# A change to a kernel

A Trainium2 kernel in Tile for eight cores. Each change is traced through the code before it is run; then its result is given, and at the end why.

## The inputs

From the reference program:

~~~python
kernel_name = 'mk_flamingo_gated_d1_seqx_r4_44239e'
~~~

The reference program's inputs, by name, type and shape, before any split over the cores:

~~~text
x: bfloat16 [16, 128, 256]
ctx_1024: bfloat16 [16, 128, 256]
g_xattn: bfloat16 [1]
g_ffn: bfloat16 [1]
L0_ffn_router_w: bfloat16 [256, 8]
L0_ffn_w1: bfloat16 [8, 256, 1024]
L0_ffn_b1: bfloat16 [8, 1024]
L0_ffn_w2: bfloat16 [8, 1024, 256]
L0_ffn_b2: bfloat16 [8, 256]
~~~

## The kernel

This version passes the check below.

~~~python
import numpy as np
import ml_dtypes
import concourse.bass as bass
import concourse.tile as tile
from concourse import libnrt, mybir
BF = mybir.dt.bfloat16
F32 = mybir.dt.float32
U32 = mybir.dt.uint32
I32 = mybir.dt.int32
ACTF = mybir.ActivationFunctionType
ALU = mybir.AluOpType
P = 128
D = 256
S = 128
NB = 2
E = 8
H = 1024
HC = 8
C = 64
BIG = 256.0
EPS = 1e-5
CORES = ("core_a", "core_b", "hbm")
def input_shard_spec():
    return {"x": (CORES, None, None), "ctx_1024": (CORES, None, None)}
def _tables():
    heads, hd = 16, 16
    half = hd // 2
    gam = 1.0 - np.exp(np.linspace(np.log(1.0 / 32.0), np.log(1.0 / 512.0), heads))
    base = (np.arange(0, hd, 2, dtype=np.float64) + 0.4 * hd) / (1.4 * hd)
    pos = np.arange(S, dtype=np.float64)
    scale = base[None, :] ** (pos / 512.0)[:, None]
    inv = 1.0 / 10000.0 ** (np.arange(half, dtype=np.float64) / half)
    ang = pos[:, None] * inv[None, :]
    sgn = np.tile(np.array([-1.0, 1.0]), half)
    dec = gam[None, :] ** (pos - 64.0)[:, None]
    out = []
    for down in (True, False):
        sc = 1.0 / scale if down else scale
        dc = 1.0 / dec if down else dec
        cos = np.repeat(np.cos(ang) * sc, 2, axis=-1)
        sin = np.repeat(np.sin(ang) * sc, 2, axis=-1) * sgn[None, :]
        out.append((dc[:, :, None] * cos[:, None, :]).reshape(S, D))
        out.append((dc[:, :, None] * sin[:, None, :]).reshape(S, D))
    return out
def _bf(a):
    return np.ascontiguousarray(a.astype(np.float32)).astype(ml_dtypes.bfloat16)
def _pack(cols):
    off, pos, parts = {}, 0, []
    for k, v in cols.items():
        off[k] = (pos, v.shape[1])
        parts.append(v)
        pos += v.shape[1]
        if pos % 2:
            parts.append(np.zeros((P, 1)))
            pos += 1
    return np.concatenate(parts, axis=1), off
def _consts():
    p = np.arange(P)
    ml = p % 64
    a = {}
    a["ident"] = np.eye(P)
    ev = ((p // 16) % 2 == 0).astype(np.float64)[:, None]
    a["even"] = np.concatenate([ev, 1.0 - ev], axis=1)
    a["causal"] = (ml[:, None] <= np.arange(64)[None, :]).astype(np.float64)
    a["bdiag"] = (p[:, None] // 16 == p[None, :] // 16).astype(np.float64)
    b = {}
    b["tri"] = (p[:, None] < p[None, :]).astype(np.float64) - BIG * np.eye(P)
    b["iota8"] = np.tile(np.arange(E, dtype=np.float64)[None, :], (P, 1))
    return _pack(a), _pack(b)
def kernel(tc, ins, outs):
    nc = tc.nc
    (ca, offa), (cb, offb) = _consts()
    tabs = _tables()
    tk_dram = nc.inline_tensor(_bf(np.concatenate(tabs[0:2], axis=1)), name="rope_k")
    ca = np.concatenate([ca] + tabs[2:4], axis=1)
    ca_dram = nc.inline_tensor(_bf(ca), name="const_a")
    cb_dram = nc.inline_tensor(_bf(cb), name="const_b")
    with tc.sbuf_pool(name="sb", bufs=1) as sb:
        fin = [sb.tile([P, w], BF, name=f"fin{k}") for k, w in enumerate((D, P, P))]
        every = [sb.tile([P, 8, w], BF, name=f"every{k}") for k, w in enumerate((D, D))]
        rx = [sb.tile([P, 2, 8, C], BF, name=f"rx{b}") for b in range(NB)]
        yr = [[sb.tile([P, 8, C], BF, name=f"yr{b}{c}") for c in range(2)] for b in range(NB)]
        crx = sb.tile([1, 8, NB], F32, name="crx")
        shared = [t[:] for t in (*every, *rx, *yr[0], *yr[1], crx)]
        with tc.collective(replica_groups=[list(range(8))], shared_outs=shared, sems=13) as cc:
            with tc.manual_schedule():
                _compute(tc, cc, sb, ins, outs[0], fin, every, rx, yr, crx, offa, offb, ca, cb, tk_dram, ca_dram, cb_dram)
            _gather(tc, cc, outs[0], fin, every, 2)
def _gather(tc, cc, out, fin, every, k):
    nc = tc.nc
    sems = cc.sems[7:13]
    b, cs = ((0, slice(0, D)), (1, slice(0, P)), (1, slice(P, D)))[k]
    ov = out.rearrange("(r b) s d -> b s r d", r=8)[b]
    for arm in tc.SwitchCoreId([mybir.EngineType.Pool, mybir.EngineType.SP], n=256):
        me = arm.logical % 8
        phys = [libnrt.logical_to_physical_core_id(arm.logical - me + r, arm.node_id_4, trn_type="TRN2") for r in range(8)]
        assert phys[me] == arm.pa.phys
        mask = [libnrt.get_dma_mask_from_physical(p, phys[0]) for p in phys]
        full = max(bin(m).count("1") for m in mask)
        far = [int(bin(m).count("1") < full) for m in mask]
        if me == 0:
            if k == 1:
                continue
            for p in {b, k}:
                cs = slice(0, D) if k == 0 else slice(P * (p - 1), P * p)
                nc.sync.dma_start(out=ov[:, 0, cs], in_=fin[p][:])
            for f in (1, 0):
                rs_ = [r for r in range(1, 8) if far[r] == f]
                lo, hi = rs_[0], rs_[-1] + 1
                assert rs_ == list(range(lo, hi))
                for p in {b, k}:
                    cc.wait_inc(sems[2 * p + f], sum(bin(mask[r]).count("1") for r in rs_), acquire=[every[b][:, lo:hi, :]])
                nc.sync.dma_start(out=ov[:, lo:hi, :], in_=every[b][:, lo:hi, :])
        else:
            pa = libnrt.PhysicalAddress.from_phys(phys[0], node_id=arm.node_id_4)
            cc.remote_dma(every[b][:, me, cs], fin[k][:], remote_sem=sems[2 * k + far[me]], pid=pa.pnc, routing_id=pa.rid,
                          dma_engine_mask=mask[me])
def _compute(tc, cc, sb, ins, out, fin, every, rx, yr, crx, offa, offb, ca, cb, tk_dram, ca_dram, cb_dram):
    nc = tc.nc
    x, ctx = ins["x"], ins["ctx_1024"]
    xs = sb.tile([P, NB, D], BF, name="xs")
    nc.sync.dma_start(out=xs[:], in_=x.rearrange("b s d -> s b d"))
    tk = sb.tile([P, 2, D], BF, name="tk")
    nc.scalar.dma_start(out=tk[:], in_=tk_dram[:].rearrange("p (a d) -> p a d", a=2))
    gx = sb.tile([P, 2], BF, name="gx")
    cx = sb.tile([P, NB, D], BF, name="cx")
    nc.sync.dma_start(out=cx[:], in_=ctx.rearrange("b s d -> s b d"))
    nc.scalar.dma_start(out=gx[:, 0:1], in_=ins["g_xattn"].rearrange("(o n) -> o n", o=1).to_broadcast([P, 1]))
    cat = sb.tile([P, ca.shape[1]], BF, name="cat")
    tq = cat[:, ca.shape[1] - 2 * D:].rearrange("p (a d) -> p a d", a=2)
    nc.sync.dma_start(out=cat[:], in_=ca_dram[:])
    wr = sb.tile([P, 2, E], BF, name="wr")
    b1r = sb.tile([P, P], BF, name="b1r")
    cbt = sb.tile([P, cb.shape[1]], BF, name="cbt")
    nc.vector.memset(b1r[64:128, :], 0.0)
    nc.gpsimd.dma_start(out=wr[:], in_=ins["L0_ffn_router_w"].rearrange("(c p) e -> p c e", p=P))
    nc.gpsimd.dma_start(out=cbt[:], in_=cb_dram[:])
    nc.scalar.dma_start(out=gx[:, 1:2], in_=ins["g_ffn"].rearrange("(o n) -> o n", o=1).to_broadcast([P, 1]))
    nc.gpsimd.dma_start(out=b1r[0:64, :], in_=ins["L0_ffn_b1"].rearrange("e (c p) -> (e c) p", p=P))
    nc.gpsimd.dma_start(out=b1r[64:80, :], in_=ins["L0_ffn_b2"].rearrange("e (c p) -> (e c) p", p=P))
    mine_p = nc.gpsimd.partition_id()
    mine = nc.sync.partition_id()
    w1 = sb.tile([P, 2, H], BF, name="w1")
    w2 = sb.tile([P, HC, D], BF, name="w2")
    nc.sync.dma_start(out=w1[:], in_=ins["L0_ffn_w1"][bass.ds(mine, 1)].rearrange("o (c p) h -> p (o c) h", p=P))
    nc.sync.dma_start(out=w2[:], in_=ins["L0_ffn_w2"][bass.ds(mine, 1)].rearrange("o (c p) d -> p (o c) d", p=P))
    def cv(k):
        if k in offa:
            o, n = offa[k]
            return cat[:, o:o + n]
        o, n = offb[k]
        return cbt[:, o:o + n]
    nc.scalar.preload_act_table(ACTF.Gelu)
    ones = sb.tile([P, P], BF, name="ones")
    iotac = sb.tile([P, C], BF, name="iotac")
    dum = sb.tile([P, P], BF, name="dum")
    nc.vector.memset(dum[:], 0.0)
    mhalf = sb.tile([P, NB], F32, name="mhalf")
    nc.vector.memset(mhalf[:], -0.5)
    nc.vector.memset(ones[:], 1.0)
    hT = [sb.tile([P, HC, 8, C], BF, name=f"hT{b}") for b in range(NB)]
    yT = [[sb.tile([P, 8, C], BF, name=f"yT{b}{c}") for c in range(2)] for b in range(NB)]
    def spin(bank, n, w=512):
        for _ in range(n):
            nc.tensor.matmul(bank[:, 0:w], lhsT=dum[:], rhs=dum[:, 0:1].to_broadcast([P, w]), start=True, stop=True, skip_group_check=True)
    pe, act, dve = nc.tensor, nc.scalar, nc.vector
    k_reg = {}
    for eng in (pe, act, dve):
        k_reg[eng] = {v: eng.alloc_register(f"k{v}") for v in (1, 2, 4, 8, C)}
        for v, r in k_reg[eng].items():
            eng.reg_mov(r, v)
    tg = sb.tile([P, 2], F32, name="tg")
    nc.scalar.activation(tg[:, 0:1], gx[:, 0:1], ACTF.Tanh)
    bst = sb.tile([P, NB, 6], F32, name="bst")
    mv = sb.tile([P, NB, 2], F32, name="mv")
    rs = sb.tile([P, NB], F32, name="rs")
    ve = sb.tile([P, NB], F32, name="ve")
    rsg = sb.tile([P, NB], F32, name="rsg")
    for b in range(NB):
        nc.vector.bn_stats(bst[:, b, :], xs[:, b, :])
    for b in range(NB):
        nc.vector.bn_aggr(mv[:, b, :], bst[:, b, :])
    nc.vector.tensor_scalar(ve[:], mv[:, :, 1], EPS, None, ALU.add)
    nc.gpsimd.tensor_tensor(rs[:], ve[:], mhalf[:], ALU.pow)
    nc.gpsimd.tensor_tensor(rsg[:], rs[:], tg[:, 0:1].to_broadcast([P, NB]), ALU.mult)
    ev = sb.tile([P, 2], F32, name="ev")
    nc.gpsimd.tensor_copy(ev[:], cv("even"))
    nc.gpsimd.iota(iotac[:], pattern=[[1, C]], base=-int(BIG), channel_multiplier=0, allow_small_or_imprecise_dtypes=True)
    def pairs(ap):
        return ap.rearrange("p (i two) -> p i two", two=2)
    def rope(pr, src, tab, b):
        nc.vector.tensor_tensor(pr[b][:, 0, :], src, tab[:, 0, :], ALU.mult)
        nc.vector.tensor_tensor(pairs(pr[b][:, 1, :]), pairs(src)[:, :, ::-1], pairs(tab[:, 1, :]), ALU.mult)
    kp = [sb.tile([P, 2, D], BF, name=f"kp{b}") for b in range(NB)]
    qp = [sb.tile([P, 2, D], BF, name=f"qp{b}") for b in range(NB)]
    xc = [sb.tile([P, D], BF, name=f"xc{b}") for b in range(NB)]
    for b in range(NB):
        rope(kp, cx[:, b, :], tk, b)
    for b in range(NB):
        nc.vector.tensor_scalar(xc[b][:], xs[:, b, :], mv[:, b, 0:1], rsg[:, b:b + 1], ALU.subtract, ALU.mult)
    for b in range(NB):
        rope(qp, xc[b][:], tq, b)
    kT = sb.tile([P, 4, P], BF, name="kT")
    qT = [sb.tile([P, 2, 2, P], BF, name=f"qT{b}") for b in range(NB)]
    sm = [[sb.tile([P, 4, 64], BF, name=f"sm{b}{r}") for r in range(4)] for b in range(NB)]
    stt = sb.tile([P, 4, P], BF, name="stt")
    x1 = [sb.tile([P, D], BF, name=f"x1_{b}") for b in range(NB)]
    bst2 = sb.tile([P, NB, 6], F32, name="bst2")
    mv2 = sb.tile([P, NB, 2], F32, name="mv2")
    rs2 = sb.tile([P, NB], F32, name="rs2")
    ve2 = sb.tile([P, NB], F32, name="ve2")
    whl = sb.tile([P, 2, 2, E], BF, name="whl")
    with tc.psum_pool(name="psa", bufs=1) as psa:
        def bank(k, w=512):
            return psa.tile([P, w], F32, name=k, tag="s", bufs=4)
        o = [psa.tile([P, D], F32, name=f"o{b}", tag=f"o{b}") for b in range(NB)]
        def tp(k, shape, nm, dt=F32):
            return psa.tile(shape, dt, name=nm, tag=f"tp{k}")
        def turn(dst, pr, c):
            cs = slice(c * P, (c + 1) * P)
            nc.tensor.matmul(dst, lhsT=pr[:, 0, cs], rhs=cv("ident"), start=True, stop=False)
            nc.tensor.matmul(dst, lhsT=pr[:, 1, cs], rhs=cv("ident"), start=False, stop=True)
        spin(bank("wet"), 8)
        tpk = psa.tile([P, 4, P], F32, name="tpk", tag="s", bufs=4)
        for b in range(NB):
            for c in range(2):
                turn(tpk[:, 2 * b + c, :], kp[b], c)
        nc.scalar.copy(kT[:], tpk[:])
        st = psa.tile([P, 4, P], F32, name="st", tag="s", bufs=4)
        for b in range(NB):
            for c in range(2):
                cs = slice(c * P, (c + 1) * P)
                nc.tensor.matmul(st[:, 2 * b + c, :], lhsT=kp[b][0:64, 0, cs], rhs=cx[0:64, b, cs], start=True, stop=False)
                nc.tensor.matmul(st[:, 2 * b + c, :], lhsT=kp[b][0:64, 1, cs], rhs=cx[0:64, b, cs], start=False, stop=True)
        nc.vector.tensor_tensor(stt[:], st[:], cv("bdiag").unsqueeze(1).to_broadcast([P, 4, P]), ALU.mult)
        tpq = [tp(b, [P, 2, P], f"tpq{b}") for b in range(NB)]
        for b in range(NB):
            for c in range(2):
                turn(tpq[b][:, c, :], qp[b], c)
        for b in range(NB):
            nc.tensor.matmul(o[b][:], lhsT=cv("ident"), rhs=xs[:, b, :], start=True, stop=False, skip_group_check=True)
        wm = psa.tile([P, E], F32, name="wm", tag="s", bufs=4)
        for c in range(2):
            nc.tensor.matmul(wm[:], lhsT=ones, rhs=wr[:, c, :], start=(c == 0), stop=(c == 1))
        for par in range(2):
            nc.scalar.activation(qT[0][:, :, par, :], tpq[0][:], ACTF.Copy, scale=ev[:, par:par + 1])
        nc.vector.tensor_scalar(qT[1][:, :, 1, :], tpq[1][:], ev[:, 1:2], None, ALU.mult)
        nc.scalar.activation(qT[1][:, :, 0, :], tpq[1][:], ACTF.Copy, scale=ev[:, 0:1])
        for b in range(NB):
            for c in range(2):
                nc.gpsimd.memset(yT[b][c][:], 0.0)
        b1T = sb.tile([P, P], F32, name="b1T")
        wmm = sb.tile([P, E], F32, name="wmm")
        wcf = sb.tile([P, 2, E], F32, name="wcf")
        nc.scalar.activation(wmm[:], wm[:], ACTF.Copy, scale=1.0 / D)
        nc.scalar.activation(tg[:, 1:2], gx[:, 1:2], ACTF.Tanh)
        spin(bank("wet"), 4)
        sps = [[None] * 4 for _ in range(NB)]
        def score(b, r):
            if b == 1 and r < 2:
                sps[b][r] = tp(r, [P, 4, 64], f"sps{b}{r}")
            else:
                sps[b][r] = psa.tile([P, 4, 64], F32, name=f"sps{b}{r}", tag="s", bufs=4)
            for c in range(2):
                for blk in range(2):
                    nc.tensor.matmul(
                        sps[b][r][64 * blk:64 * blk + 64, 2 * c:2 * c + 2, :],
                        lhsT=kT[32 * r:32 * r + 32, 2 * b + c, 64 * blk:64 * blk + 64],
                        rhs=qT[b][32 * r:32 * r + 32, c, :, 64 * blk:64 * blk + 64],
                        start=True, stop=True)
        def past(b):
            for c in range(2):
                for par in range(2):
                    nc.tensor.matmul(o[b][64:128, c * P:(c + 1) * P], lhsT=qT[b][:, c, par, 64:128], rhs=stt[:, 2 * b + c, :],
                                     start=False, stop=False, skip_group_check=True)
        for r in range(4):
            score(0, r)
        for r in range(2):
            score(1, r)
        past(0)
        past(1)
        for r in range(2, 4):
            score(1, r)
        cau = cv("causal").unsqueeze(1).to_broadcast([P, 4, 64])
        for b, r in ((0, 1), (0, 2), (1, 0), (1, 1), (1, 2)):
            nc.scalar.copy(sm[b][r][:], sps[b][r][:])
        for b, r in ((0, 0), (0, 3)):
            nc.vector.tensor_tensor(sm[b][r][:], sps[b][r][:], cau, ALU.mult)
        nc.gpsimd.tensor_tensor(sm[0][1][:], sm[0][1][:], cau, ALU.mult)
        nc.vector.tensor_tensor(sm[0][2][:], sm[0][2][:], cau, ALU.mult)
        nc.vector.tensor_tensor(sm[1][0][:], sm[1][0][:], cau, ALU.mult)
        nc.vector.tensor_tensor(sm[1][3][:], sps[1][3][:], cau, ALU.mult)
        nc.gpsimd.tensor_tensor(sm[1][1][:, 0:2, :], sm[1][1][:, 0:2, :], cau[:, 0:2, :], ALU.mult)
        nc.vector.tensor_tensor(sm[1][2][:], sm[1][2][:], cau, ALU.mult)
        nc.vector.tensor_tensor(sm[1][1][:, 2:4, :], sm[1][1][:, 2:4, :], cau[:, 2:4, :], ALU.mult)
        def attend(b, rows):
            for r in rows:
                for c in range(2):
                    for par in range(2):
                        h = c * 8 + r * 2 + par
                        for blk in range(2):
                            nc.tensor.matmul(
                                o[b][64 * blk:64 * blk + 64, h * 16:h * 16 + 16],
                                lhsT=sm[b][r][64 * blk:64 * blk + 64, 2 * c + par, :],
                                rhs=cx[64 * blk:64 * blk + 64, b, h * 16:h * 16 + 16],
                                start=False, stop=True, skip_group_check=True)
        nc.gpsimd.tensor_tensor(wcf[:], wr[:], wmm[:].unsqueeze(1).to_broadcast([P, 2, E]), ALU.subtract)
        nc.gpsimd.tensor_copy(whl[:, 0, :, :], wcf[:])
        nc.gpsimd.tensor_tensor(whl[:, 1, :, :], wcf[:], whl[:, 0, :, :], ALU.subtract)
        attend(0, (0, 3, 2, 1))
        xtp, x1T = [None] * NB, [None] * NB
        nc.scalar.copy(x1[0][:], o[0][:])
        attend(1, (0, 3))
        nc.vector.bn_stats(bst2[:, 0, :], x1[0][:])
        def turn_x1(b):
            xtp[b] = tp(b, [P, 2, P], f"xtp{b}", BF)
            x1T[b] = sb.tile([P, 2, P], BF, name=f"x1T{b}")
            for c in range(2):
                nc.tensor.transpose(xtp[b][:, c, :], x1[b][:, c * P:(c + 1) * P], cv("ident"))
            nc.scalar.copy(x1T[b][:], xtp[b][:])
        attend(1, (2, 1))
        nc.scalar.copy(x1[1][:], o[1][:])
        spin(bank("wet"), 1)
        turn_x1(0)
        spin(bank("wet"), 1, 384)
        nc.vector.bn_aggr(mv2[:, 0, :], bst2[:, 0, :])
        nc.vector.bn_stats(bst2[:, 1, :], x1[1][:])
        turn_x1(1)
        b1p = psa.tile([P, P], BF, name="b1p", tag="s", bufs=4)
        nc.tensor.transpose(b1p[:], b1r[:], cv("ident"))
        nc.scalar.copy(b1T[:], b1p[:])
        spin(bank("wet"), 1)
        nc.vector.bn_aggr(mv2[:, 1, :], bst2[:, 1, :])
        nc.vector.tensor_scalar(ve2[:], mv2[:, :, 1], EPS, None, ALU.add)
        ngm = sb.tile([P, NB], F32, name="ngm")
        nc.gpsimd.tensor_scalar(ngm[:], mv2[:, :, 0], -1.0, None, ALU.mult)
        nc.gpsimd.tensor_tensor(rs2[:], ve2[:], mhalf[:], ALU.pow)
        xn = [sb.tile([P, D], BF, name=f"xn{b}") for b in range(NB)]
        lg = [tp(0, [P, E], "lg0"), psa.tile([P, E], F32, name="lg1", tag="s", bufs=4)]
        for b in range(NB):
            k = 0
            for c in range(2):
                for hl in range(2):
                    nc.tensor.matmul(lg[b][:], lhsT=x1T[b][:, c, :], rhs=whl[:, hl, c, :], start=(k == 0), stop=(k == 3))
                    k += 1
        ops = [psa.tile([P, D], F32, name=f"ops{b}", tag=f"o{b}") for b in range(NB)]
        for b in range(NB):
            nc.tensor.matmul(ops[b][:], lhsT=cv("ident"), rhs=x1[b][:], start=True, stop=False, skip_group_check=True)
        m8 = sb.tile([P, NB, 8], F32, name="m8")
        i8 = sb.tile([P, NB, 8], U32, name="i8")
        def top(b):
            nc.vector.max(m8[:, b, :], lg[b][:])
            nc.vector.max_index(i8[:, b, :], m8[:, b, :], lg[b][:])
        s12 = sb.tile([P, NB, 2, E], BF, name="s12")
        rk = [tp(1, [P, E], "rk0"), tp(0, [P, E], "rk1")]
        nmr = sb.tile([P, NB], F32, name="nmr")
        nc.gpsimd.tensor_tensor(nmr[:], ngm[:], rs2[:], ALU.mult)
        for b in range(NB):
            top(b)
            nc.vector.tensor_tensor(s12[:, b], cv("iota8").unsqueeze(1).to_broadcast([P, 2, E]),
                                    i8[:, b, 0:2].unsqueeze(2).to_broadcast([P, 2, E]), ALU.is_equal)
            for k in range(2):
                nc.tensor.matmul(rk[b][:], lhsT=cv("tri"), rhs=s12[:, b, k, :], start=(k == 0), stop=(k == 1))
            if b == 0:
                spin(bank("wet"), 1)
        ct = psa.tile([1, NB, E], F32, name="ct", tag="s", bufs=4)
        for k in range(2):
            nc.tensor.matmul(ct[:], lhsT=ones[:, 0:1], rhs=s12[:, :, k, :], start=(k == 0), stop=(k == 1))
        pes = [sb.tile([P, E, C], BF, name=f"pes{b}") for b in range(NB)]
        xds = [sb.tile([P, 2, E, C], BF, name=f"xds{b}") for b in range(NB)]
        csend = sb.tile([1, 8, NB], F32, name="csend")
        cni = sb.tile([1, 1], I32, name="cni")
        cnf = sb.tile([1, 5, NB], F32, name="cnf")
        cnr = sb.tile([1, 5, NB], I32, name="cnr")
        def normal(b):
            nc.scalar.activation(xn[b][:], x1[b][:], ACTF.Identity, bias=nmr[:, b:b + 1], scale=rs2[:, b:b + 1])
        def sel(eng, b, src, h):
            es = slice(4 * h, 4 * h + 4)
            eng.tensor_tensor(pes[b][:, es, :], iotac.unsqueeze(1).to_broadcast([P, 4, C]), src[:, es].unsqueeze(2).to_broadcast([P, 4, C]), ALU.is_equal)
        def disp(b):
            for h in range(2):
                es = slice(4 * h, 4 * h + 4)
                for c in range(2):
                    xd = psa.tile([P, 4, C], F32, name=f"xd{c}", tag="s", bufs=4)
                    nc.tensor.matmul(xd[:], lhsT=xn[b][:, c * P:(c + 1) * P], rhs=pes[b][:, es, :], start=True, stop=True)
                    if c == 0 or b == 0 and h == 0:
                        nc.scalar.activation(xds[b][:, c, es, :], xd[:], ACTF.Copy)
                    else:
                        nc.vector.tensor_copy(xds[b][:, c, es, :], xd[:])
        def a2a(dst, src, k, pattern="R p S f -> S p R f"):
            return cc.remote_dma_broadcast_einops(dst, src, remote_sem=cc.sems[k], rearrange=pattern)
        normal(0)
        dl = sb.tile([P, NB], F32, name="dl")
        nc.gpsimd.tensor_tensor(dl[:], m8[:, :, 0], m8[:, :, 1], ALU.subtract)
        nc.gpsimd.tensor_tensor(dl[:], dl[:], rs2[:], ALU.mult)
        th = sb.tile([P, NB], F32, name="th")
        nc.scalar.activation(csend[:].rearrange("o e b -> o b e"), ct[:], ACTF.Copy)
        nc.scalar.activation(th[:], dl[:], ACTF.Tanh, scale=0.5)
        sel(nc.vector, 0, rk[0], 0)
        sel(nc.vector, 0, rk[0], 1)
        incs = [None] * 7
        nc.vector.tensor_scalar(xn[1][:], x1[1][:], mv2[:, 1, 0:1], rs2[:, 1:2], ALU.subtract, ALU.mult)
        sel(nc.vector, 1, rk[1], 0)
        nc.vector.reduce_max(cni[:], csend[:].rearrange("o e b -> o (e b)"), axis=mybir.AxisListType.X)
        incs[2] = a2a(crx[:], csend[:], 2)
        wt = sb.tile([P, NB, 2], F32, name="wt")
        nc.gpsimd.tensor_scalar(wt[:, :, 0], th[:], 0.5, 0.5, ALU.mult, ALU.add)
        nc.gpsimd.tensor_scalar(wt[:, :, 1], th[:], -0.5, 0.5, ALU.mult, ALU.add)
        nc.gpsimd.tensor_scalar(wt[:], wt[:], tg[:, 1:2], None, ALU.mult)
        d12 = sb.tile([P, NB, 2, E], F32, name="d12")
        nc.gpsimd.tensor_tensor(d12[:], s12[:], wt[:].unsqueeze(3).to_broadcast([P, NB, 2, E]), ALU.mult)
        gt = sb.tile([P, NB, E], BF, name="gt")
        nc.gpsimd.tensor_tensor(gt[:], d12[:, :, 0, :], d12[:, :, 1, :], ALU.add)
        disp(0)
        sel(nc.vector, 1, rk[1], 1)
        incs[0] = a2a(rx[0][:], xds[0][:], 0, "R p c S s -> S p c R s")
        disp(1)
        incs[1] = a2a(rx[1][:], xds[1][:], 1, "R p c S s -> S p c R s")
        hps = [psa.tile([P, 8, C], F32, name=f"hp{i}", tag="s", bufs=4) for i in range(3)]
        for h in hps:
            nc.tensor.matmul(h[:], lhsT=dum[:], rhs=dum[:, 0:1].to_broadcast([P, 8 * C]), start=True, stop=True)
        def dense():
            turns = iter(range(99))
            def ring(shape, nm, dt=F32):
                return tp(next(turns) % 2, shape, nm, dt)
            b2 = sb.tile([E, D], BF, name="b2")
            nc.scalar.dma_start(out=b2[:], in_=ins["L0_ffn_b2"][:, :])
            gtp = ring([E, NB * P], "gtp", BF)
            for b in range(NB):
                nc.tensor.transpose(gtp[:, b * P:(b + 1) * P], gt[:, b, :], cv("ident"))
            gT = sb.tile([E, NB * P], BF, name="gT")
            nc.scalar.copy(gT[:], gtp[:])
            for b in range(NB):
                nc.tensor.matmul(ops[b][:], lhsT=gT[:, b * P:(b + 1) * P], rhs=b2[:], start=False, stop=False, skip_group_check=True)
            xnT = sb.tile([P, 2, NB * P], BF, name="xnT")
            tx = ring([P, 2, NB * P], "tx", BF)
            for c in range(2):
                for b in range(NB):
                    nc.tensor.transpose(tx[:, c, b * P:(b + 1) * P], xn[b][:, c * P:(c + 1) * P], cv("ident"))
            nc.scalar.copy(xnT[:], tx[:])
            gf = sb.tile([P, NB, E], F32, name="gf")
            nc.vector.tensor_copy(gf[:], gt[:])
            nc.vector.memset(gt[:], 0.0)
            hd = sb.tile([P, HC, NB * P], BF, name="hd")
            u1 = sb.tile([P, 2, H], BF, name="u1")
            u2 = sb.tile([P, HC, D], BF, name="u2")
            ue = sb.tile([P, HC + NB], F32, name="ue")
            yd = sb.tile([P, D], BF, name="yd")
            with tc.For_i(0, E, 1) as e:
                nc.scalar.dma_start(out=u1[:], in_=ins["L0_ffn_w1"][bass.ds(e, 1)].rearrange("o (c p) h -> p (o c) h", p=P))
                nc.scalar.dma_start(out=u2[:], in_=ins["L0_ffn_w2"][bass.ds(e, 1)].rearrange("o (c p) d -> p (o c) d", p=P))
                nc.vector.tensor_copy(ue[:, 0:HC], b1T[:, bass.ds(e * HC, HC)])
                nc.vector.tensor_copy(ue[:, HC:], gf[:, :, bass.ds(e, 1)])
                for hc in range(HC):
                    hq = ring([P, NB * P], "hq")
                    for c in range(2):
                        nc.tensor.matmul(hq[:], lhsT=u1[:, c, hc * P:(hc + 1) * P], rhs=xnT[:, c, :], start=(c == 0), stop=(c == 1))
                    nc.scalar.activation(hd[:, hc, :], hq[:], ACTF.Gelu, bias=ue[:, hc:hc + 1])
                for b in range(NB):
                    yq = ring([P, D], "yq")
                    for hc in range(HC):
                        nc.tensor.matmul(yq[:], lhsT=hd[:, hc, b * P:(b + 1) * P], rhs=u2[:, hc, :], start=(hc == 0), stop=(hc == HC - 1))
                    nc.vector.tensor_scalar(yd[:], yq[:], ue[:, HC + b:HC + b + 1], None, ALU.mult)
                    nc.tensor.matmul(ops[b][:], lhsT=cv("ident"), rhs=yd[:], start=False, stop=False, skip_group_check=True)
        cc.wait_inc(cc.sems[2], incs[2], acquire=[crx[:]])
        nc.vector.tensor_reduce(cnf[:, 0:4, :], crx[:].rearrange("o (q two) b -> o q b two", two=2), axis=mybir.AxisListType.X, op=ALU.max)
        nc.vector.tensor_reduce(cnf[:, 4, :], cnf[:, 0:4, :].rearrange("o q b -> o b q"), axis=mybir.AxisListType.X, op=ALU.max)
        nc.vector.tensor_scalar(cnr[:], cnf[:], 1.0, float(C), ALU.max, ALU.min)
        most = nc.alloc_registers("most", engines=[mybir.EngineType.PE, mybir.EngineType.Activation, mybir.EngineType.DVE, mybir.EngineType.SP, mybir.EngineType.Pool])
        for eng in (pe, act, dve, nc.sync, nc.gpsimd):
            eng.load([r for r in most if r.engine == eng.engine], cni[0:1, :])
        over = nc.snap(most, donate=True, min_val=0, max_val=NB * P)
        with tc.If(over > C):
            dense()
        bown = sb.tile([P, HC + 2], F32, name="bown")
        nc.gpsimd.tensor_copy(bown[:, 0:HC], b1T[:, bass.ds(mine_p * HC, HC)])
        nc.gpsimd.tensor_copy(bown[:, HC:HC + 2], b1T[:, bass.ds(mine_p * 2 + E * HC, 2)])
        shp, n_reg = {}, {}
        for eng, qs in ((pe, range(5)), (act, [4]), (dve, [4])):
            n_reg[eng] = [eng.alloc_register(f"n{i}") for i in range(len(qs) * NB)]
            eng.load(n_reg[eng], cnr[0:1, qs[0]:qs[-1] + 1, :].rearrange("o q b -> o (q b)"))
        def shapes(b):
            for eng, qs in ((pe, (4, 0, 1, 2, 3, 5)), (act, [4, 5]), (dve, [4, 5])):
                k, n = k_reg[eng], n_reg[eng]
                one = (k[1], k[1])
                sr = [eng.shape_register(len(qs) * b + i) for i in range(len(qs))]
                pats = [[(k[1], n[(2 * min(q, 4) if eng is pe else 0) + b]), (k[C], k[(2, 2, 2, 2, 8, 4)[q]]), one, one] for q in qs]
                for i in range(0, len(qs), 4):
                    eng.move_shape(sr[i:i + 4], pats[i:i + 4])
                shp.update({(eng, b, q): r for q, r in zip(qs, sr)})
        shapes(0)
        pesg = [sb.tile([P, E, C], BF, name=f"pesg{b}") for b in range(NB)]
        for b in range(NB):
            nc.vector.tensor_tensor(pesg[b][:], pes[b][:], gt[:, b, :].unsqueeze(2).to_broadcast([P, E, C]), ALU.mult)
        pts = [sb.tile([P, 4, P], BF, name=f"pts{b}") for b in range(NB)]
        def turn_sel():
            ptp = tp(1, [P, NB, 4, P], "ptp", BF)
            for b in range(NB):
                for q in range(4):
                    nc.tensor.transpose(ptp[:, b, q, :], pesg[b][:, 2 * q:2 * q + 2, :].rearrange("p e c -> p (e c)"), cv("ident"))
            for b in range(NB):
                nc.scalar.copy(pts[b][:], ptp[:, b])
        yp = [None] * 2
        def spans(k):
            return [(0, 8, 4)] if k == 0 else [(2 * q, 2 * q + 2, q) for q in range(4)]
        def mm1(b, hc):
            hp = hps[(b * HC + hc) % 3]
            for q in range(4):
                for c in range(2):
                    sh = shp[pe, b, q]
                    nc.tensor.matmul(hp[:, 2 * q:2 * q + 2].shape_from_register(sh), lhsT=w1[:, c, hc * P:(hc + 1) * P],
                                     rhs=rx[b][:, c, 2 * q:2 * q + 2].shape_from_register(sh), start=(c == 0), stop=(c == 1))
            sh = shp[act, b, 4]
            nc.scalar.activation(hT[b][:, hc].shape_from_register(sh), hp[:].shape_from_register(sh), ACTF.Gelu, bias=bown[:, hc:hc + 1])
        def send_y(b, c):
            k = 3 + 2 * b + c
            incs[k] = a2a(yr[b][c][:], yT[b][c][:], k)
        def mm2(b, c, hc):
            if hc == 0:
                yp[c] = psa.tile([P, 8, C], F32, name="yl", tag="s", bufs=4) if b else tp(c, [P, 8, C], f"yp{c}")
            for lo, hi, q in spans(hc):
                sh = shp[pe, b, q]
                nc.tensor.matmul(yp[c][:, lo:hi].shape_from_register(sh), lhsT=w2[:, hc, c * P:(c + 1) * P],
                                 rhs=hT[b][:, hc, lo:hi].shape_from_register(sh), start=(hc == 0), stop=(hc == HC - 1), skip_group_check=True)
            if hc == HC - 1:
                sh = shp[dve, b, 4]
                nc.vector.tensor_scalar(yT[b][c][:].shape_from_register(sh), yp[c][:].shape_from_register(sh), bown[:, HC + c:HC + c + 1], None, ALU.add)
                send_y(b, c)
        def mm2_halves(b, c):
            for g in range(2):
                y = psa.tile([P, 4, C], F32, name="yh", tag="s", bufs=4) if g else tp(0, [P, 4, C], "yh")
                for hc in range(HC):
                    for lo, hi, q in [(0, 4, 5)] if hc == 0 else [(0, 2, 2 * g), (2, 4, 2 * g + 1)]:
                        sh = shp[pe, b, q]
                        nc.tensor.matmul(y[:, lo:hi].shape_from_register(sh), lhsT=w2[:, hc, c * P:(c + 1) * P],
                                         rhs=hT[b][:, hc, 4 * g + lo:4 * g + hi].shape_from_register(sh), start=(hc == 0), stop=(hc == HC - 1), skip_group_check=True)
                dst, bias = yT[b][c][:, 4 * g:4 * g + 4], bown[:, HC + c:HC + c + 1]
                sh = shp[dve, b, 5]
                nc.vector.tensor_scalar(dst.shape_from_register(sh), y[:].shape_from_register(sh), bias, None, ALU.add)
            send_y(b, c)
        yss = [[[sb.tile([P, 2, P], BF, name=f"yss{b}{c}{h}") for h in range(2)] for c in range(2)] for b in range(NB)]
        def turn_y(b, c):
            k = 3 + 2 * b + c
            cc.wait_inc(cc.sems[k], incs[k], acquire=[yr[b][c][:]])
            for h in range(2):
                ytp = psa.tile([P, 2, P], BF, name="ytp", tag="s", bufs=4)
                for q in range(2):
                    nc.tensor.transpose(ytp[:, q, :], yr[b][c][:, 4 * h + 2 * q:4 * h + 2 * q + 2, :].rearrange("p e s -> p (e s)"), cv("ident"))
                if h:
                    nc.scalar.copy(yss[b][c][h][:], ytp[:])
                else:
                    nc.vector.tensor_copy(yss[b][c][h][:], ytp[:])
        def comb(b, c):
            cs = slice(c * P, (c + 1) * P)
            for q in range(4):
                nc.tensor.matmul(ops[b][:, cs], lhsT=pts[b][:, q, :], rhs=yss[b][c][q // 2][:, q % 2, :], start=False, stop=(q == 3), skip_group_check=True)
            if b:
                nc.vector.tensor_copy(fin[1 + c][:], ops[b][:, cs])
            elif c:
                nc.scalar.copy(fin[0][:], ops[b][:])
        lag = 2
        steps = [(b, hc) for b in range(NB) for hc in range(HC)]
        for i in range(len(steps) + lag):
            if i < len(steps):
                b, hc = steps[i]
                if hc == 0:
                    if b:
                        shapes(b)
                    cc.wait_inc(cc.sems[b], incs[b], acquire=[rx[b][:]])
                mm1(b, hc)
            if i == len(steps):
                turn_sel()
            if i >= lag:
                b, hc = steps[i - lag]
                mm2(b, 0, hc)
                if b == 0:
                    mm2(b, 1, hc)
        mm2_halves(1, 1)
        turn_y(0, 0)
        turn_y(0, 1)
        comb(0, 0)
        comb(0, 1)
        _gather(tc, cc, out, fin, every, 0)
        for c in range(2):
            turn_y(1, c)
            comb(1, c)
            if c == 0:
                _gather(tc, cc, out, fin, every, 1)
~~~

## The check

Each version is built for the chip and then run in the instruction-level simulator with its race detector on. The run must end, and the outputs must be finite and agree with the reference within bounds. A version can fail by a data race, a semaphore race, a deadlock, NaN or inf, wrong values, a read of memory that it has not written, or a refusal by the build. The simulator fills memory that was never written with NaN and refuses most reads of bytes that still belong to an earlier tile. Tile gives a tile its slot at its first write; tiles of one tag take their slots in the order in which the code first writes them, while other ready work may be reordered; a deadlock over slots is found when the kernel is built.

## Change 1, to the kernel above

~~~diff
--- before.py
+++ after.py
@@ -82,13 +82,13 @@
         yr = [[sb.tile([P, 8, C], BF, name=f"yr{b}{c}") for c in range(2)] for b in range(NB)]
         crx = sb.tile([1, 8, NB], F32, name="crx")
         shared = [t[:] for t in (*every, *rx, *yr[0], *yr[1], crx)]
-        with tc.collective(replica_groups=[list(range(8))], shared_outs=shared, sems=13) as cc:
+        with tc.collective(replica_groups=[list(range(8))], shared_outs=shared, sems=16) as cc:
             with tc.manual_schedule():
                 _compute(tc, cc, sb, ins, outs[0], fin, every, rx, yr, crx, offa, offb, ca, cb, tk_dram, ca_dram, cb_dram)
             _gather(tc, cc, outs[0], fin, every, 2)
 def _gather(tc, cc, out, fin, every, k):
     nc = tc.nc
-    sems = cc.sems[7:13]
+    sems = cc.sems[7:16]
     b, cs = ((0, slice(0, D)), (1, slice(0, P)), (1, slice(P, D)))[k]
     ov = out.rearrange("(r b) s d -> b s r d", r=8)[b]
     for arm in tc.SwitchCoreId([mybir.EngineType.Pool, mybir.EngineType.SP], n=256):
@@ -114,7 +114,7 @@
         else:
             pa = libnrt.PhysicalAddress.from_phys(phys[0], node_id=arm.node_id_4)
             cc.remote_dma(every[b][:, me, cs], fin[k][:], remote_sem=sems[2 * k + far[me]], pid=pa.pnc, routing_id=pa.rid,
-                          dma_engine_mask=mask[me])
+                          dma_engine_mask=mask[me], local_sem=sems[6 + k])
 def _compute(tc, cc, sb, ins, out, fin, every, rx, yr, crx, offa, offb, ca, cb, tk_dram, ca_dram, cb_dram):
     nc = tc.nc
     x, ctx = ins["x"], ins["ctx_1024"]
@@ -366,6 +366,7 @@
         ct = psa.tile([1, NB, E], F32, name="ct", tag="s", bufs=4)
         for k in range(2):
             nc.tensor.matmul(ct[:], lhsT=ones[:, 0:1], rhs=s12[:, :, k, :], start=(k == 0), stop=(k == 1))
+        spin(bank("wet"), 1)
         pes = [sb.tile([P, E, C], BF, name=f"pes{b}") for b in range(NB)]
         xds = [sb.tile([P, 2, E, C], BF, name=f"xds{b}") for b in range(NB)]
         csend = sb.tile([1, 8, NB], F32, name="csend")
@@ -414,11 +415,7 @@
         disp(0)
         sel(nc.vector, 1, rk[1], 1)
         incs[0] = a2a(rx[0][:], xds[0][:], 0, "R p c S s -> S p c R s")
-        disp(1)
-        incs[1] = a2a(rx[1][:], xds[1][:], 1, "R p c S s -> S p c R s")
         hps = [psa.tile([P, 8, C], F32, name=f"hp{i}", tag="s", bufs=4) for i in range(3)]
-        for h in hps:
-            nc.tensor.matmul(h[:], lhsT=dum[:], rhs=dum[:, 0:1].to_broadcast([P, 8 * C]), start=True, stop=True)
         def dense():
             turns = iter(range(99))
             def ring(shape, nm, dt=F32):
@@ -462,19 +459,18 @@
                         nc.tensor.matmul(yq[:], lhsT=hd[:, hc, b * P:(b + 1) * P], rhs=u2[:, hc, :], start=(hc == 0), stop=(hc == HC - 1))
                     nc.vector.tensor_scalar(yd[:], yq[:], ue[:, HC + b:HC + b + 1], None, ALU.mult)
                     nc.tensor.matmul(ops[b][:], lhsT=cv("ident"), rhs=yd[:], start=False, stop=False, skip_group_check=True)
-        cc.wait_inc(cc.sems[2], incs[2], acquire=[crx[:]])
-        nc.vector.tensor_reduce(cnf[:, 0:4, :], crx[:].rearrange("o (q two) b -> o q b two", two=2), axis=mybir.AxisListType.X, op=ALU.max)
-        nc.vector.tensor_reduce(cnf[:, 4, :], cnf[:, 0:4, :].rearrange("o q b -> o b q"), axis=mybir.AxisListType.X, op=ALU.max)
-        nc.vector.tensor_scalar(cnr[:], cnf[:], 1.0, float(C), ALU.max, ALU.min)
         most = nc.alloc_registers("most", engines=[mybir.EngineType.PE, mybir.EngineType.Activation, mybir.EngineType.DVE, mybir.EngineType.SP, mybir.EngineType.Pool])
         for eng in (pe, act, dve, nc.sync, nc.gpsimd):
             eng.load([r for r in most if r.engine == eng.engine], cni[0:1, :])
         over = nc.snap(most, donate=True, min_val=0, max_val=NB * P)
         with tc.If(over > C):
             dense()
-        bown = sb.tile([P, HC + 2], F32, name="bown")
-        nc.gpsimd.tensor_copy(bown[:, 0:HC], b1T[:, bass.ds(mine_p * HC, HC)])
-        nc.gpsimd.tensor_copy(bown[:, HC:HC + 2], b1T[:, bass.ds(mine_p * 2 + E * HC, 2)])
+        for h in hps:
+            nc.tensor.matmul(h[:], lhsT=dum[:], rhs=dum[:, 0:1].to_broadcast([P, 8 * C]), start=True, stop=True)
+        cc.wait_inc(cc.sems[2], incs[2], acquire=[crx[:]])
+        nc.vector.tensor_reduce(cnf[:, 0:4, :], crx[:].rearrange("o (q two) b -> o q b two", two=2), axis=mybir.AxisListType.X, op=ALU.max)
+        nc.vector.tensor_reduce(cnf[:, 4, :], cnf[:, 0:4, :].rearrange("o q b -> o b q"), axis=mybir.AxisListType.X, op=ALU.max)
+        nc.vector.tensor_scalar(cnr[:], cnf[:], 1.0, float(C), ALU.max, ALU.min)
         shp, n_reg = {}, {}
         for eng, qs in ((pe, range(5)), (act, [4]), (dve, [4])):
             n_reg[eng] = [eng.alloc_register(f"n{i}") for i in range(len(qs) * NB)]
@@ -489,6 +485,11 @@
                     eng.move_shape(sr[i:i + 4], pats[i:i + 4])
                 shp.update({(eng, b, q): r for q, r in zip(qs, sr)})
         shapes(0)
+        disp(1)
+        incs[1] = a2a(rx[1][:], xds[1][:], 1, "R p c S s -> S p c R s")
+        bown = sb.tile([P, HC + 2], F32, name="bown")
+        nc.gpsimd.tensor_copy(bown[:, 0:HC], b1T[:, bass.ds(mine_p * HC, HC)])
+        nc.gpsimd.tensor_copy(bown[:, HC:HC + 2], b1T[:, bass.ds(mine_p * 2 + E * HC, 2)])
         pesg = [sb.tile([P, E, C], BF, name=f"pesg{b}") for b in range(NB)]
         for b in range(NB):
             nc.vector.tensor_tensor(pesg[b][:], pes[b][:], gt[:, b, :].unsqueeze(2).to_broadcast([P, E, C]), ALU.mult)
~~~

### Trace

1. Hunks in order.
 - `sems=13` becomes 16, and `cc.sems[7:16]` is now a slice of nine.
 - The sender's `remote_dma` gains `local_sem=sems[6 + k]`.
 - One `spin(bank("wet"), 1)` is added after `ct` (tag `s`, four slots).
 - `disp(1)` and `incs[1]` leave their place before the `If`; so do the three `hps` fills.
 - The `hps` fills, then the `crx` wait with its reductions, now follow the `If`.
 - `disp(1)`, `incs[1]` and `bown` now follow `shapes(0)`.

2. Semaphore indices. For k = 0, 1, 2, remote semaphores are local indices 0..5 (`2 * k + far[me]`), and local ones are 6, 7, 8, that is cc.sems 13, 14, 15. The slice `[7:16]` holds indices 0..8, so all are in range. The a2a transfers use 0..6. No index is shared, and core 0's `wait_inc(sems[2 * p + f], ...)` with p at most 2 reaches only 0..5. A local increment cannot satisfy those waits.

3. Does anyone wait on 13..15? No printed line does. Each is incremented on cores 1 to 7, once per k. The source `fin[k]` is never written again: `comb` writes `fin[0]` once and `fin[1 + c]` once per c, so no reuse needs that wait. The remaining question is whether the end of the kernel clears these semaphores without ordering against the increment. The deciding lines of `tc.collective` and of `remote_dma` are left out; this stays open as a risk, not a finding.

4. Added spin. Tag `s` is first written as ... `lg1`, `wet` (b == 0), `ct`, `wet`, then four `xd`. `lg1` is last read by `top(1)`, issued before. `ct` is read by the `csend` activation, which precedes ScalarE's `disp(0)` copies. With `lg1` and `ct` both live, the new `wet` finds a slot and has no reader. Its operands `dum` were memset early; [128, 512] fp32 is one bank. No cycle arises.

5. `hps` against `disp(0)`. The fills need three slots; the four `xd` of `disp(0)` are emptied by ScalarE and VectorE copies written before the `If`. Those copies wait only on PE matmuls already written. The fills still write full banks before any `mm1`, so the unshaped parts of `hp` are already written, and hold zero while b = 0.

6. `disp(1)` against `hps`: does it deadlock? `hps` holds three of four slots until the last `mm1`. The four `xd` of `disp(1)` must pass through one slot. `xd` 1 is written by PE, copied by ScalarE (`c == 0`), freed; `xd` 2 is copied by VectorE, freed; then the second half repeats. Each copy needs only its own matmul, and slots come from a free pool, so a strict rotation onto `hps[0]` is not implied. After the fourth copy the slot is free, and `yl` takes it at step i = 10. The serial passage closes.

7. Reads inside and after the `If`. `dense()` reads `gt`, `xn`, `b1T`, `ops`, `s12`-derived values; all are written before it. It does not read `xds[1]`, `hps`, `bown` or `cnr`. Its PSUM rings use tags tp0 and tp1; `rk[1]` in tp0 is last read by `sel(nc.vector, 1, rk[1], 1)`, still before the `If`. `xn[1]` is not altered by `dense()`, so the later `disp(1)` reads the same values.

8. Counts. `csend` is sent before the `If` through `incs[2]`; the wait comes after it. Every core sends before it waits, so a core in `dense()` only delays others. VectorE writes `cnr` before the three `eng.load`s of `n_reg`. Then `shapes(0)` sets registers, and `disp(1)` uses none of them. The first shaped use is `mm1(0, 0)`.

9. `incs[1]` and `bown`. `a2a` reads `xds[1]` after all four copies. The wait on `cc.sems[1]` comes at b = 1, hc = 0, later than the send on every core. No core needs another's rx[1] to reach its own `disp(1)`: before it only `crx` is awaited. `bown` is written on GpSimd from `b1T` in SBUF before the activation in `mm1`; its operands are legal there.

10. `pesg` reads `pes` and `gt`. Both are complete, and if `dense()` ran, `gt` was zeroed earlier on VectorE. Results keep their meaning.

11. Weighing. The PSUM passage of `disp(1)` through one slot is the riskiest new access; the immediate copies to `xds[1]` close it. The semaphore ends of 13..15 are unseen, and a semaphore race there is the main way to fail; a slot deadlock comes second. On the printed lines the forecast is a pass.

Verdict before the run: it passes the check (chance of passing: 66 in 100).

### Result

The version failed with a semaphore race.

~~~text
concourse.bass_interp.WorkerRaceCondition: Worker process crashed during simulation: 2 (exit code 1), 3 (exit code 1), 4 (exit code 1), 5 (exit code 1), 6 (exit code 1), 8 (exit code 1)
Worker 2 raised bass_rust.SemaphoreRace: Pool (I-7414) clears semaphore 114:collective_13_88 from 16 to 0 but is not ordered after these increments of it, which may then land after it:
Pool (I-1007) (incremented it to 16)
(The other workers' errors are in this exception's `raised`, and on stderr.)
~~~

## Trying a fix

Step 3 left this open: the kernel's end clears `cc.sems[13]` (`collective_13_88`) from 16 without order after Pool I-1007, which on worker 2 had raised it to 16. That is `local_sem=sems[6 + k]` at k = 0. Each sender must announce 16 per k; `cc.sems[14]` and `cc.sems[15]` have the same omission.

~~~diff
--- before.py
+++ after.py
@@ -116,4 +116,5 @@
             cc.remote_dma(every[b][:, me, cs], fin[k][:], remote_sem=sems[2 * k + far[me]], pid=pa.pnc, routing_id=pa.rid,
                           dma_engine_mask=mask[me], local_sem=sems[6 + k])
+            cc.wait_inc(sems[6 + k], 16, acquire_for_writing=[fin[k][:]])
 def _compute(tc, cc, sb, ins, out, fin, every, rx, yr, crx, offa, offb, ca, cb, tk_dram, ca_dram, cb_dram):
     nc = tc.nc
~~~

The announcement covers all three local semaphores, and the end of the kernel waits for every announced count before the clear. `fin[k]` has no later writer, so no engine is held earlier. Core 0 sends nothing and relies on the join to pad its arm. The main risk is the count: 16 is shown for worker 2 only, and a far core's narrower mask might give less and leave the wait unmet. That weighs moderately against a pass. Chance of passing: 77 in 100.

The patched version deadlocked.

~~~text
concourse.bass_interp.DeadlockException: Deadlock detected!
 Core 5 deadlocked waiting for Sem97 (barrier_Pool_Activation_PE_DVE_SP_release), sem=0 is_ge 1 in instruction I-8171
 Core 5 deadlocked waiting for Sem97 (barrier_Pool_Activation_PE_DVE_SP_release), sem=0 is_ge 1 in instruction I-8173
~~~

### A second try, on top of the first

The first try's diagnosis stands, since no semaphore race is reported now, but its patch likely fell short in the count. Core 5 is stuck with Sem97, the release of the five-engine barrier, at 0 in I-8171 and I-8173; that fits an end-of-kernel wait that one engine never passes. The patch announced 16 in every sending arm. The code derives `far` from masks with fewer bits than `full`, and core 0 counts each sender by `bin(mask[r]).count("1")`, not by 16. The local semaphore of a masked transfer likely gains by the same measure: 16 on worker 2, less on a far core such as 5 may be. A repair must announce what each arm's own transfer adds; `bin(mask[me]).count("1")` gives that for all three k, and the join pads the arms that announce less.

~~~diff
--- before.py
+++ after.py
@@ -116,5 +116,5 @@
             cc.remote_dma(every[b][:, me, cs], fin[k][:], remote_sem=sems[2 * k + far[me]], pid=pa.pnc, routing_id=pa.rid,
                           dma_engine_mask=mask[me], local_sem=sems[6 + k])
-            cc.wait_inc(sems[6 + k], 16, acquire_for_writing=[fin[k][:]])
+            cc.wait_inc(sems[6 + k], bin(mask[me]).count("1"), acquire_for_writing=[fin[k][:]])
 def _compute(tc, cc, sb, ins, out, fin, every, rx, yr, crx, offa, offb, ca, cb, tk_dram, ca_dram, cb_dram):
     nc = tc.nc
~~~

Each sender now announces the number of bits in its own mask, which still gives 16 where the mask is full and no unreachable total where it is narrower. The semaphores stay announced, so the clear stays ordered. The risk is that the local gain does not follow the mask: then a far core would end with an increment beyond its announced count, and the clear could race with it again. The match with core 0's remote count outweighs that. Chance of passing: 77 in 100.

The patched version passed the check.

The run confirms that announcing each transfer's own bit count orders the clears and can be met; the patched version was not run on a chip. It cures the fault and keeps the whole change. The first try's "Each sender must announce 16 per k" is false: the count is `bin(mask[me]).count("1")`. That local increments follow the mask was a guess at left-out lines, which this run bears out.

## Why change 1 failed

The rule that decides the case is that a clear must be ordered after every increment of the semaphore made before it; it comes from the first message. At the end of a Tile kernel every announced count is waited for; the three local semaphores had none announced. Before the change the sends had no `local_sem`, and the slice's six remote semaphores had their counts announced on core 0, so no increment lay outside that final wait.

The second and third runs together bear out another rule: an announced count must be one that the transfer reaches. The deadlock message names only the barrier, but the count is all that differs between the two runs. A masked send adds its mask's bits to the local semaphore, as to the remote one, so 16 in every arm is too many for a narrower mask.

On a chip only the checker objects as far as the printed code shows: no printed line consumes these semaphores, and no output depends on them. A late increment leaving a stale count for a later kernel is not run and not shown.

The trace in hindsight. Step 3 found the fact that decides the case, "No printed line does", and asked the right question about the clear, then left it as "a risk, not a finding". The printed code pointed to the answer: the remote semaphores 0 to 5 of the slice have a `wait_inc` with a count and `acquire=`, and the a2a semaphores have `incs[k]`, whereas the new three had no announced count. That `fin[k]` is never rewritten removes the need to protect the buffer, not the need to announce the count.

Step 11 ranked this risk first among the failures yet forecast a pass, so the weight was wrong.

Steps 4 to 6, on the slots of tag `s`, are consistent with the patched version, which keeps those moves and passes in the simulator. The trace named no definite second fault. The count of the local increment, on which the first try failed, could be suspected from `sum(bin(mask[r]).count("1") for r in rs_)` on core 0.

To carry over. When a change adds a `local_sem=` to a remote DMA, look for the `wait_inc` that announces its count on the sending core; without one, or some other order between the two, the clear at the end is not ordered after the increment, even if no buffer needs the wait. With a `dma_engine_mask`, take that count from the mask's bits, not as a fixed 16.
